# A change to a kernel

A Trainium2 kernel in raw Bass. Each change is traced through the code before it is run; then its result is given, and at the end why.

## The inputs

From the reference program:

~~~python
kernel_name = 'mk_gnn_resnorm_d4_gnn_r8_9f2984'
~~~

The reference program's inputs, by name, type and shape:

~~~text
x: float32 [6250, 64]
src: int32 [200000]
dst: int32 [200000]
edge_attr_16: float32 [200000, 16]
edge_attr_64: float32 [200000, 64]
edge_weight1: float32 [200000, 1]
L0_gnn_u: float32 [1, 64]
L0_gnn_W1: float32 [64, 256]
L0_gnn_b1: float32 [256]
L0_gnn_W2: float32 [256, 64]
L0_gnn_b2: float32 [64]
L1_gnn_u: float32 [16, 1]
L1_gnn_W1: float32 [257, 128]
L1_gnn_b1: float32 [128]
L1_gnn_W2: float32 [128, 64]
L1_gnn_b2: float32 [64]
L1_gnn_gamma: float32 [64]
L1_gnn_beta: float32 [64]
L2_gnn_W1: float32 [128, 64]
L2_gnn_b1: float32 [64]
L2_gnn_W2: float32 [64, 64]
L2_gnn_b2: float32 [64]
L2_gnn_Wg: float32 [64, 64]
L2_gnn_bg: float32 [64]
L3_gnn_W_l: float32 [64, 64]
L3_gnn_b_l: float32 [64]
L3_gnn_W_r: float32 [64, 64]
L3_gnn_b_r: float32 [64]
L3_gnn_W_e: float32 [16, 64]
L3_gnn_att: float32 [4, 16]
L3_gnn_bias: float32 [64]
L3_gnn_gamma: float32 [64]
L3_gnn_beta: float32 [64]
~~~

## The kernel

This version passes the check below. Parts that the changes do not touch are left out, as marked.

~~~python
import itertools
import numpy as np
import concourse.bass as bass
from concourse import mybir
from contextlib import ExitStack
F32 = mybir.dt.float32
I32 = mybir.dt.int32
BF16 = mybir.dt.bfloat16
ALU = mybir.AluOpType
ACT = mybir.ActivationFunctionType
AX = mybir.AxisListType
ds = bass.ds
P = 128
N = 6250
E = 200000
D = 64
H = E // 2
# ... lines 18 to 20 left out
W = 512
C = 4
NG = H // W
TAIL = H - NG * W
AHEAD = 4
LAG = 3
UNROLL = 4
SEARCH_ROWS, SEARCH_KEYS = 35, 65
SR, SC = 64, E // 64
# ... lines 30 to 34 left out
HEADS, HC, ED = 4, 16, 16
LOGN = 18
SF = (1 << LOGN) // P
# ... lines 38 to 40 left out
class Stage(ExitStack):
# ... lines 42 to 44 left out
    def __exit__(self, *what):
        if self.sems and what[0] is None:
# ... lines 47 to 49 left out
class Group:
    def __init__(self, it, base, unroll=UNROLL):
        self.it, self.base, self.unroll = it, base, unroll
        self.n = base if it is None else it * unroll + base
        self.row = self.n * W
        self.w = TAIL if it is None and base == NG else W
        self.p = self.w // C
        self.zero = it is None and base == 0
        self.last = it is None and base == NG
        self.late = it is None and base + LAG > NG
    def slot(self, slots):
        return self.base % slots
    def turn(self, slots):
        return self.base // slots if self.it is None else self.it * (self.unroll // slots) + self.base // slots
def run_ticks(eng, a, b, steps, settled=LAG + AHEAD, unroll=UNROLL):
    def tick(t):
        for lag, step in steps:
            if 0 <= t - lag <= NG:
                step(Group(None, t - lag))
    end = min(b, NG)
    count = max(end - max(a, settled), 0) // unroll
    if count < 2:
        count, end = 0, b
    for t in range(a, end - count * unroll):
        tick(t)
    if count:
        with eng.Fori(0, count) as i:
            it = eng.snap(i)
            for t in range(end - count * unroll, end - (count - 1) * unroll):
                for lag, step in steps:
                    step(Group(it, t - lag, unroll))
        for t in range(end, b):
            tick(t)
def each_group(eng, *steps):
    run_ticks(eng, 0, NG + 1 + max(lag for lag, _ in steps), steps)
def wait_from(eng, sem, value):
    if not isinstance(value, int) or value > 0:
        eng.wait_ge(sem, value)
def snapped(eng, value):
    return value if isinstance(value, int) else eng.snap(value)
def by_edge(table, h, row, width):
    half = table[h * H:(h + 1) * H, :][ds(row, width), :]
    return half.rearrange("(p c) f -> p c f", c=C)
def interleaved(table, row, width):
    return table[ds(row, width), :].rearrange("(p k) f -> p (k f)", k=2 * C)
def both_halves(table, row, width):
    rows = table.rearrange("(h r) f -> r h f", h=2)[ds(row, width), :, :]
    return rows.rearrange("(p c) h f -> p h c f", c=C)
def index_loads(table, ix):
    for h in range(2):
# ... lines 100 to 105 stand in the diff
    return bank[0:q, :].rearrange("q (c p) -> q p c", c=C)[:, 0:g.p, :]
def turn_to_features(nc, bank, by_edges, g, ident, q=P):
    for cc in range(C):
        mm = nc.tensor.transpose(bank[0:q, cc * P:cc * P + g.p], by_edges[0:g.p, cc, :, :].rearrange("p h f -> p (h f)"), ident[0:g.p, 0:g.p])
    return mm
def turn_in_order(nc, bank, by_edges, g, ident):
    for cc in range(C):
        mm = nc.tensor.transpose(by_place(bank, g)[:, :, cc], by_edges[0:g.p, cc, :, :].rearrange("p h f -> p (h f)"), ident[0:g.p, 0:g.p])
    return mm
def turn_to_edges(nc, bank, t, g, ident):
    for cc in range(C):
        mm = nc.tensor.transpose(bank[0:g.p, cc, :], by_place(t, g)[:, :, cc], ident[:, :])
    return mm
def build(nc, x, src, dst, ea16, ea64, ew, w0a, b0a, w0b, b0b, u1, w1a, b1a, w1b, b1b, g1, be1,
          w2a, b2a, w2b, b2b, w2g, b2g, wl, bl, wr, br, we, att, bias3, g3, be3, out):
    ctx = ExitStack()
    with ctx:
        def dram(name, shape, dt):
            return nc.dram_tensor(name, shape, dt, kind="Internal").ap()
        t1 = dram("t1", [E, 2 * D], F32)
        t2 = dram("t2", [E, D], F32)
        t3 = dram("t3", [E, T3], F32)
        tops = dram("tops", [2 * HEADS, H], F32)
        start2 = dram("start2", [E, D], F32)
        start3 = dram("start3", [E, D], F32)
        wsum = dram("wsum", [E, 1], F32)
        srcs_all, dsts_all = (dram(n, [P * SF, 1], I32) for n in ("srcs_all", "dsts_all"))
        srcs, dsts = srcs_all[0:E, :], dsts_all[0:E, :]
# ... lines 134 to 136 left out
        marks = dram("marks", [2, 2, 2, H], BF16)
# ... lines 138 to 140 left out
        def sb(c, name, shape, dt=F32):
            return c.enter_context(nc.sbuf_tensor(f"{name}_{next(serial)}", shape, dt))
        def ps(c, name, shape, dt=F32):
            return c.enter_context(nc.psum_tensor(f"{name}_{next(serial)}", shape, dt))
        def sem(c, name):
            c.sems.append(nc.alloc_semaphore(f"{name}_{next(serial)}"))
            return c.sems[-1]
        X = sb(ctx, "X", [P, NJ, D])
        ident = sb(ctx, "ident", [P, P])
# ... lines 150 to 154 left out
        ix3, ix4 = (sb(ctx, n, [P, NG + 1, 2, C], I32) for n in ("ix3", "ix4"))
        order = [{k: sb(ctx, f"{k}{o}", [P, NJ], dt) for k, dt in
                  (("first", I32), ("last", I32), ("span", F32), ("cnt", F32))} for o in range(2)]
        with Stage(nc) as c:
# ... lines 159 to 163 left out
            with Stage(nc) as cc:
                setup(nc, sb, ps, sem, x, src, dst, X, ident, nid, valid, sel2, si, di, flip,
                      Marks(nc, sb, ps, sem, cc, 0, dst, marks, ident, ew, wsum), ends)
            marks_1 = Marks(nc, sb, ps, sem, c, 1, srcs, marks, ident)
            sort_and_edge_sums(nc, sb, ps, sem, si, di, flip, srcs_all, dsts_all, ends, ends_1, marks_1, blank, src, ix4,
                               ea64, marks, t1, wsum, wn, ident, sel2)
        node_chain(nc, sb, ps, sem, X, order[0], order[1], srcs, nid, ident, prime, t1, (w2a[D:2 * D, :], w2a[0:D, :]), None, tabg[0], tabo[0], start2, tuple(index_loads(dsts, ix3)),
                   (wn, w0a, b0a, w0b, b0b, u1, w1a, b1a, w1b, b1b, g1, be1))
        edges_3(nc, sb, ps, sem, ix3, marks, tabg[0], start2, prime, start3, t2, ident, b2a, w2b, b2b, w2g, b2g)
        node_chain(nc, sb, ps, sem, X, order[1], order[0], dst, nid, ident, prime, t2, (wl, wr), (bl, br), tabg[1], tabo[1], start3)
        lasts = sb(ctx, "lasts", [P, NJ, T3])
        edges_4(nc, sb, ps, sem, ix4, ea16, marks, tabg[1], start3, prime, t3, tops, lasts, ident, sel2, we, att)
        finish_4(nc, sb, ps, sem, X, order[0], t3, tops, lasts, ident, valid, bias3, g3, be3, out)
def node_rows(flat):
    cut = FULLP // 16 * 16
    for a, b in ((0, cut), (cut, FULLP)):
        yield slice(a, b), NJ, flat[a * NJ:b * NJ, :].rearrange("(p j) f -> p j f", j=NJ)
    yield slice(FULLP, FULLP + 1), LASTJ, flat[FULLP * NJ:N, :].rearrange("(p j) f -> p j f", j=LASTJ)
ROW = LOGN - 7
def network():
    for k in range(1, LOGN + 1):
        if k >= ROW:
            yield "sign", k
        if k > ROW:
            yield "turn", k
            for j in range(k - 1, ROW - 1, -1):
                yield "step", k, j - ROW
# ... lines 191 to 201 left out
def setup(nc, sb, ps, sem, x, src, dst, X, ident, nid, valid, sel2, si, di, flip, marks, ends):
    with Stage(nc) as c:
# ... lines 204 to 210 left out
        with nc.Block() as block:
            @block.sync
            def _(sp):
# ... lines 214 to 217 left out
                for t, k in ((si, src), (di, dst)):
                    for part, rows in sort_rows(k):
                        sp.dma_start(t[part, 0:rows.shape[1]], rows).then_inc(pairs_in, 16)
# ... lines 221 to 227 left out
            def _(pool):
                nc.gpsimd.memset(zerop[:, :], 0.0).then_inc(made, 1)
                nc.gpsimd.memset(ones2[:, :], 1.0).then_inc(made, 1)
                nc.gpsimd.iota(nodei[:, :], pattern=[[1, NJ]], base=0, channel_multiplier=NJ).then_inc(made, 1)
                nc.gpsimd.iota(parti[:, :], pattern=[[0, 1]], base=0, channel_multiplier=1).then_inc(made, 1)
# ... lines 233 to 241 left out
            def _(dve):
# ... lines 243 to 251 left out
                for k in range(ROW, LOGN):
                    at = k - ROW + 1
# ... lines 254 to 263 left out
            def _(pe):
                pe.wait_ge(made, 5)
                marks.turn(pe)
def sort_rows(flat):
    full, rest = E // SF, E % SF
# ... lines 269 to 282 left out
def sort_and_edge_sums(nc, sb, ps, sem, si, di, flip, srcs, dsts, ends, ends_1, marks_1, blank, src, ix4, ea64, marks, t1, wsum, wn, ident, sel2):
    steps = list(network())
# ... lines 285 to 290 left out
    with Stage(nc) as c:
# ... lines 292 to 294 left out
        mk = [sb(c, f"mk{i}", [2, 2, W], BF16) for i in range(AHEAD)]
        feat = [sb(c, f"feat{i}", [P, W]) for i in range(2)]
        run = [[sb(c, f"run{k}{i}", [P, W]) for i in range(2)] for k in range(2)]
# ... lines 298 to 303 left out
        ea_in = [sem(c, f"ea_in{i}") for i in range(AHEAD)]
        stored = [sem(c, f"stored{i}") for i in range(2)]
        turned, spread, feats, summed, maxed, rowed, drained = (
            sem(c, n) for n in ("turned", "spread", "feats", "summed", "maxed", "rowed", "drained"))
# ... lines 308 to 320 left out
        with nc.Block() as block:
            @block.sync
            def _(sp):
                def load(g):
                    s, row = g.slot(AHEAD), snapped(sp, g.row)
                    wait_from(sp, spread, g.n - AHEAD + 1)
                    for h in range(2):
                        sp.dma_start(ea[s][0:g.p, :, h, :], by_edge(ea64, h, row, g.w)).then_inc(ea_in[s], 16)
                    sp.dma_start(mk[s][:, :, 0:g.w], marks[0][:, :, ds(row, g.w)]).then_inc(ea_in[s], 16)
                index_rows = list(index_loads(src, ix4))
                sp.wait_ge(blank.cleared, 1)
                for n in range(NG + 1):
                    if n % 16 == 8 and index_rows:
                        to, rows_in = index_rows.pop(0)
                        sp.dma_start(to, rows_in).then_inc(indexed, 16)
# ... lines 336 to 343 left out
            def _(pool):
# ... lines 345 to 363 left out
            def _(dve):
# ... lines 365 to 383 left out
                for i, what in enumerate(steps):
# ... lines 385 to 388 left out
                    else:
                        dve.wait_ge(step, done)
                        if what[0] == "sign":
                            at = what[1] - ROW
                            nc.vector.tensor_scalar(then[:, :], now[:, :], flip[:, at:at + 1], None, ALU.mult).then_inc(step, 1)
# ... lines 394 to 433 left out
            def _(pe):
# ... lines 435 to 456 left out
                def turn_keys(t):
                    pe.wait_ge(step, TURNS[t])
                    now, _ = keys_at(t)
# ... lines 460 to 468 left out
            def _(act):
# ... lines 470 to 482 left out
                def keys_back(t):
                    _, then = keys_at(t)
# ... lines 485 to 491 left out
class Marks:
    def __init__(self, nc, sb, ps, sem, c, o, key, marks, ident, ew=None, wsum=None):
        self.nc, self.o, self.flat, self.marks, self.ident, self.ew, self.wsum = nc, o, key.rearrange("e o -> (e o)"), marks, ident, ew, wsum
# ... lines 495 to 507 left out
    def load(self, sp):
        rows = self.flat.rearrange("(p f) -> p f", f=SC)
        sp.dma_start(self.edge[:, 1:SC + 1], rows).then_inc(self.edges_in, 16)
        with self.nc.allow_non_contiguous_dma(reason="one key of each row"):
            sp.dma_start(self.edge[1:SR, 0:1], rows[0:SR - 1, SC - 1:SC]).then_inc(self.edges_in, 16)
        if self.ew is not None:
            sp.dma_start(self.wt[:, :], self.ew.rearrange("(p f) o -> p (f o)", f=SC)).then_inc(self.w_in, 16)
# ... lines 515 to 549 left out
    def turn(self, pe):
        nc = self.nc
        pe.wait_ge(self.carries, 2)
        nc.tensor.matmul(self.pe1[:, 0:SR], self.wrun[:, SC - 1:SC], self.ident[0:SR, 0:SR], start=True, stop=True)
        nc.tensor.matmul(self.pe1[:, SR:2 * SR], self.wprod[:, SC - 1:SC], self.ident[0:SR, 0:SR], start=True, stop=True).then_inc(self.cturn, 1)
        pe.wait_ge(self.cback, 2)
        nc.tensor.matmul(self.pe2[:, :], self.cscan[:, 0:SR], self.ident[0:1, 0:1], start=True, stop=True).then_inc(self.cturn, 1)
class Ends:
    def __init__(self, nc, sb, ps, sem, c, key, info, nid, rowlast, lent=None):
# ... lines 559 to 567 left out
        self.below1, self.below2, self.below3, self.row, self.upto, self.before = (
            sb(c, n, [P, NJ]) for n in ("below1", "below2", "below3", "row", "upto", "before"))
# ... lines 570 to 572 left out
        self.tops_in, self.lows, self.prefill, self.rows_in, self.keys_in, self.v, self.shifted = (
            sem(c, n) for n in ("tops_in", "lows", "prefill", "rows_in", "keys_in", "v", "shifted"))
    def load(self, sp):
        flat = self.key.rearrange("e o -> (e o)")
        block_last = flat.rearrange("(q s) -> q s", s=KT * KC)[:, KT * KC - 1:KT * KC].rearrange("q o -> o q")
        with self.nc.allow_non_contiguous_dma(reason="the last key of each block"):
            sp.dma_start(self.top[:, 0:KT], block_last.to_broadcast((P, KT))).then_inc(self.tops_in, 16)
            sp.dma_start(self.low[:, :], flat.rearrange("(q r s) -> q r s", r=KT, s=KC)[:, :, KC - 1]).then_inc(self.lows, 16)
# ... lines 581 to 655 left out
        nc.vector.tensor_scalar(info["first"][:, :], self.f1[:, :], float(NONE), None, ALU.add).then_inc(self.v, 1)
        nc.vector.tensor_scalar(info["last"][:, :], self.l2[:, :], float(NONE), None, ALU.add).then_inc(self.v, 1)
class SortedEnds(Ends):
# ... lines 659 to 661 left out
        self.last = sb(c, "last", [P, SF // SORTED_KEYS], I32)
# ... lines 663 to 670 left out
    def load(self, pool):
        pool.wait_ge(self.lows, 32)
        pool.dma_start(self.top[:, 0:SORTED_BLOCKS], self.blocklast[0:SORTED_BLOCKS, :].rearrange("b o -> o b").to_broadcast((P, SORTED_BLOCKS))).then_inc(self.tops_in, 16)
# ... lines 674 to 722 left out
        self.nc, self.zeros = nc, sb(c, "zeros", [P, self.width])
        self.flat = table.rearrange("r f -> (r f)").rearrange("(p n) -> p n", p=P)
# ... lines 725 to 739 left out
def node_chain(nc, sb, ps, sem, X, info, info_next, key, nid, ident, prime, source, weights, biases, tabg, tabo, start, indices=(), mlp=None):
    width = 2 * D if mlp else D
    FEW = 13 if mlp else 0
    NU = len(UNITS)
    with Stage(nc) as c:
# ... lines 745 to 747 left out
        keyi, feature, at, place = (sb(c, n, [P, 1], I32) for n in ("keyi", "feature", "at", "place"))
# ... lines 749 to 754 left out
        cleared, small_in, weights_in, chain, ready, indexed = (sem(c, n) for n in ("cleared", "small_in", "weights_in", "chain", "ready", "indexed"))
        rows_in = [sem(c, f"rows_in{u}") for u in range(NU)]
# ... lines 757 to 786 left out
        with nc.Block() as block:
            @block.sync
            def _(sp):
                sp.dma_start(carry[:, :], source[H - 1:H, :].to_broadcast((P, width))).then_inc(small_in, 16)
                sp.dma_start(keyi[:, :], key[H:H + 1, :].to_broadcast((P, 1))).then_inc(small_in, 16)
                if mlp:
                    sp.dma_start(W1[:, :], w0a).then_inc(weights_in, 16)
                    sp.dma_start(W2[:, :, :], w0b.rearrange("(q p) f -> p q f", q=2)).then_inc(weights_in, 16)
                    with nc.allow_non_contiguous_dma(reason="biases by partition"):
                        sp.dma_start(B1[:, :], b0a.rearrange("(q p) -> p q", q=2)).then_inc(weights_in, 16)
                        sp.dma_start(C1[:, :], column_of(b1a)).then_inc(weights_in, 16)
                        sp.dma_start(VU[:, :], w1a[4 * D:4 * D + 1, :].rearrange("o f -> f o")).then_inc(weights_in, 16)
                    sp.dma_start(UB[:, :], u1[0:1, 0:1].to_broadcast((P, 1))).then_inc(weights_in, 16)
                    with nc.allow_non_contiguous_dma(reason="biases by partition"):
                        sp.dma_start(B2[:, :], column_of(b0b)).then_inc(weights_in, 16)
                        sp.dma_start(C2[:, :], column_of(b1b)).then_inc(weights_in, 16)
                    sp.dma_start(V1a[:, :], w1a[D:3 * D, :]).then_inc(weights_in, 16)
                    sp.dma_start(V1b[0:D, :], w1a[0:D, :]).then_inc(weights_in, 16)
                    sp.dma_start(V1b[D:P, :], w1a[3 * D:4 * D, :]).then_inc(weights_in, 16)
                    sp.dma_start(V2[:, :], w1b).then_inc(weights_in, 16)
                    sp.dma_start(GA[:, :], row_of(g1)).then_inc(weights_in, 16)
                    sp.dma_start(BE[:, :], row_of(be1)).then_inc(weights_in, 16)
# ... lines 809 to 812 left out
                for to, index_rows in indices:
                    sp.dma_start(to, index_rows).then_inc(indexed, 16)
# ... lines 815 to 822 left out
            def _(pool):
                nc.gpsimd.iota(feature[:, :], pattern=[[0, 1]], base=0, channel_multiplier=1).then_inc(placed, 1)
                pool.wait_ge(cleared, 1)
                for u, (a, k) in enumerate(UNITS):
                    for j in range(a, a + k):
                        nc.gpsimd.indirect_dma_start(G[:, j, :], None, source, bass.IndirectOffsetOnAxis(ap=info["last"][:, j:j + 1], axis=0),
                                                     bounds_check=E - 1, oob_is_err=False).then_inc(rows_in[u], 16)
                for u, (a, k) in enumerate(UNITS):
                    pool.wait_ge(rowed, u + 1)
                    for j in range(a, a + k):
                        nc.gpsimd.indirect_dma_start(start, bass.IndirectOffsetOnAxis(ap=info_next["first"][:, j:j + 1], axis=0), rows[:, j, D:2 * D], None,
                                                     bounds_check=E - 1, oob_is_err=False).then_inc(firsts, 16)
# ... lines 835 to 839 left out
            def _(pe):
                def turn(kind, u, columns, rows_of):
                    n, (a, k) = turn_no[kind, u], UNITS[u]
                    wait_from(pe, copies, n - 1)
                    for j in range(k):
                        mm = nc.tensor.transpose(p_turn[n % 2][0:rows_of, j * P:(j + 1) * P], columns(j), ident[:, :])
                    mm.then_inc(turns, 1)
# ... lines 847 to 905 left out
                if mlp:
                    pe.wait_ge(weights_in, 16 * 14)
# ... lines 908 to 917 left out
            def _(act):
                def copy(kind, u, to, rows_of):
                    n, (a, k) = turn_no[kind, u], UNITS[u]
                    act.wait_ge(turns, n + 1)
                    nc.scalar.activation(to[0:rows_of, 0:k * P], p_turn[n % 2][0:rows_of, 0:k * P], ACT.Copy).then_inc(copies, 1)
# ... lines 923 to 985 left out
                if mlp:
                    act.wait_ge(weights_in, 16 * 14)
# ... lines 988 to 995 left out
            def _(dve):
# ... lines 997 to 1043 left out
                def combine(u):
                    a, k = UNITS[u]
                    dve.wait_ge(rows_in[u], 16 * k)
# ... lines 1047 to 1049 left out
                def centre_1(u):
# ... lines 1051 to 1058 left out
                    link(nc.vector.tensor_tensor(v[1][:, 0:k, :], v[0][:, 0:k, :], GA[:, :].unsqueeze(1).to_broadcast((P, k, D)), ALU.mult))
                    link(nc.vector.tensor_tensor(v[0][:, 0:k, :], v[1][:, 0:k, :], BE[:, :].unsqueeze(1).to_broadcast((P, k, D)), ALU.add))
# ... lines 1061 to 1064 left out
                def pooled(u):
                    a, k = UNITS[u]
                    dve.wait_ge(rows_in[u], 16 * k)
# ... lines 1068 to 1080 left out
                def biased_rows(u):
                    a, k = UNITS[u]
                    dve.wait_ge(tabbed, u + 1)
                    nc.vector.tensor_tensor(rows[:, a:a + k, :], p_tab[:, 0:k, :], BIAS[:, :].unsqueeze(1).to_broadcast((P, k, 2 * D)), ALU.add).then_inc(rowed, 1)
                nc.vector.memset(G[:, :, :], 0.0).then_inc(cleared, 1)
                link(nc.vector.memset(eps[:, :], EPS))
                if mlp:
# ... lines 1088 to 1097 left out
                    dve.wait_ge(weights_in, 16 * 14)
# ... lines 1099 to 1105 left out
                    nc.vector.tensor_copy(s_sum[:, 0:1], reset[:, 0:1]).then_inc(ready, 1)
                link(nc.vector.tensor_scalar(atleast[:, :], info["cnt"][:, :], 1.0, None, ALU.max))
                link(nc.vector.reciprocal(per[:, :], atleast[:, :]))
                dve.wait_ge(small_in, 64 + 32 * bool(biases))
                dve.wait_ge(placed, 1)
                nc.vector.tensor_scalar(at[:, :], keyi[:, :], 6, None, ALU.logical_shift_left).then_inc(placed, 1)
                nc.vector.tensor_scalar(feature[:, :], feature[:, :], D - 1, None, ALU.bitwise_and).then_inc(placed, 1)
                dve.wait_ge(placed, 3)
                nc.vector.tensor_tensor(place[:, :], at[:, :], feature[:, :], ALU.bitwise_or).then_inc(placed, 1)
                link(nc.vector.tensor_tensor(SC[:, :, :], per_node(info["span"]), per_feature(carry[:, 0:D]), ALU.mult))
                if mlp:
                    link(nc.vector.tensor_tensor(MC[:, :, :], per_node(reset), per_feature(carry[:, D:2 * D]), ALU.add))
                for t in TICKS:
                    if mlp:
                        due(t, (5, open_0), (6, spread_0), (12, spread_1), (FEW + 1, spread_2), (7, scale_0), (5, centre_0), (FEW + 2, scale_2), (13, centre_1), (7, combine))
                        if t > 1:
                            due(t, (0, z_0))
# ... lines 1123 to 1136 stand in the diff
        p_gate = ps(c, "p_gate", [P, C * P])
        p_first, p_got, p_inter = ([ps(c, f"{n}{i}", [P, C * P]) for i in range(2)] for n in ("p_first", "p_got", "p_inter"))
# ... lines 1139 to 1151 stand in the diff
                sp.wait_ge(zeroed, 2)
                for h in range(2):
                    at = slice(h * D, (h + 1) * D)
                    for t, w in ((W2, w2b), (WG, w2g)):
                        sp.dma_start(t[at, at], w).then_inc(weights_in, 16)
# ... lines 1157 to 1174 stand in the diff
                    s = g.slot(AHEAD)
                    wait_from(pool, turned_got, g.n - AHEAD + 1)
                    for cc in range(C):
                        for h in range(2):
                            nc.gpsimd.indirect_dma_start(got[s][0:g.p, cc, h, :], None, tabg,
                                                         bass.IndirectOffsetOnAxis(ap=ix[0:g.p, g.n, h, cc:cc + 1], axis=0)).then_inc(got_in[s], 16)
                for n in range(NG + 1):
                    gather(Group(None, n))
            @block.tensor
            def _(pe):
                pe.wait_ge(weights_in, 160)
                nc.tensor.transpose(p_gate[:, 0:P], W2[:, :], ident[:, :]).then_inc(folds, 1)
                pe.wait_ge(folded, 1)
                nc.tensor.matmul(p_inter[0][:, 0:P], W2T[:, :], WG[:, :], start=True, stop=True)
                nc.tensor.matmul(p_inter[1][:, 0:1], WG[:, :], B2[:, :], start=True, stop=True).then_inc(folds, 1)
                pe.wait_ge(folded, 3)
                def interact(g):
                    s = g.slot(2)
                    pe.wait_ge(relued, g.n + 1)
                    wait_from(pe, summed, g.n - 1)
                    nc.tensor.matmul(p_inter[s][:, 0:g.w], W2[:, :], hid[s][:, 0:g.w], start=True, stop=True).then_inc(mixed, 1)
                    wait_from(pe, gates, g.n)
                    nc.tensor.matmul(p_gate[:, 0:g.w], WF[:, :], hid[s][:, 0:g.w], start=True, stop=True).then_inc(scored, 1)
                def turn_back(g):
                    s = g.slot(2)
                    pe.wait_ge(summed, g.n + 1)
# ... lines 1201 to 1210 stand in the diff
                    wait_from(pe, added, g.n - 1)
                    turn_in_order(nc, p_got[g.slot(2)], got[s], g, ident).then_inc(turned_got, 1)
                each(pe, (3, interact), (5, turn_back), (0, first_rows), (1, gathered_rows))
            @block.scalar
            def _(act):
                act.wait_ge(weights_in, 160)
                def gates_of(g):
                    s = g.slot(2)
                    act.wait_ge(scored, g.n + 1)
                    wait_from(act, products, g.n - 1)
                    nc.scalar.activation(gate[s][:, 0:g.w], p_gate[:, 0:g.w], ACT.Sigmoid, bias=BF[:, 0:1]).then_inc(gates, 1)
                def to_rows(g):
                    s = g.slot(2)
                    act.wait_ge(rowed, g.n + 1)
                    wait_from(act, stored[s], 16 * g.turn(2))
                    nc.scalar.activation(rows[s][0:g.p, :, :, :].rearrange("p h c f -> p c h f"),
                                         p_out[0:g.p, :, :].rearrange("p c (h f) -> p c h f", h=2), ACT.Copy).then_inc(drained, 1)
                    act.wait_ge(drained, g.n + 1)
                    act.dma_start(both_halves(t2, g.row, g.w), rows[s][0:g.p, :, :, :].rearrange("p h c f -> p h (c f)")).then_inc(stored[s], 16)
# ... lines 1230 to 1234 left out
                act.wait_ge(folded, 3)
                each(act, (3, gates_of), (5, to_rows), (1, relu))
                for s in range(2):
                    act.wait_ge(stored[s], 16 * ((NG + 2 - s) // 2))
            @block.vector
            def _(dve):
                nc.vector.memset(W2[:, :], 0.0).then_inc(zeroed, 1)
                nc.vector.memset(WG[:, :], 0.0).then_inc(zeroed, 1)
                nc.vector.memset(zeros[:, :], 0.0).then_inc(blank, 1)
                dve.wait_ge(folds, 1)
                nc.vector.tensor_copy(W2T[:, :], p_gate[:, 0:P]).then_inc(folded, 1)
                dve.wait_ge(folds, 2)
                nc.vector.tensor_copy(WF[:, :], p_inter[0][:, 0:P]).then_inc(folded, 1)
                nc.vector.tensor_tensor(BF[:, :], p_inter[1][:, 0:1], BG[:, :], ALU.add).then_inc(folded, 1)
                def multiply(g):
                    s = g.slot(2)
                    dve.wait_ge(gates, g.n + 1)
                    dve.wait_ge(mixed, g.n + 1)
# ... lines 1253 to 1271 stand in the diff
                    dve.wait_ge(owned, g.n + 1)
                    dve.wait_ge(turned_got, g.n + 1)
                    wait_from(dve, relued, g.n - 1)
                    nc.vector.tensor_tensor(pre[s][:, 0:g.w], own[s][:, 0:g.w], p_got[s][:, 0:g.w], ALU.add).then_inc(added, 1)
                each(dve, (4, multiply), (4, accumulate), (0, spread), (1, add))
def edges_4(nc, sb, ps, sem, ix, ea16, marks, tabg, start, prime, t3, tops, lasts, ident, sel2, we, att):
    R = 2 * HEADS
    with Stage(nc) as c:
        WE, AT = sb(c, "WE", [2 * ED, P]), sb(c, "AT", [P, P])
        AV = sb(c, "AV", [P, 1])
        blocks = [sb(c, f"blocks{i}", [P, P]) for i in range(3)]
        first, got = ([sb(c, f"{n}{i}", [P, C, 2, D]) for i in range(AHEAD)] for n in ("first", "got"))
        ea = [sb(c, f"ea{i}", [P, C, 2, ED]) for i in range(AHEAD)]
        mk = [sb(c, f"mk{i}", [P, W], BF16) for i in range(AHEAD)]
        rs = [sb(c, f"rs{i}", [2, W], BF16) for i in range(AHEAD)]
        own, fifth, act_in, logit, expo, decay, run, den = (
            [sb(c, f"{n}{i}", [P, W]) for i in range(2)] for n in ("own", "fifth", "act_in", "logit", "expo", "decay", "run", "den"))
        theirs = [sb(c, f"theirs{i}", [P, W]) for i in range(4)]
        eat = [sb(c, f"eat{i}", [2 * ED, W]) for i in range(2)]
        top = [sb(c, f"top{i}", [P, 1 + W]) for i in range(2)]
        rows = [sb(c, f"rows{i}", [P, 2, C, T3]) for i in range(2)]
        p_first, p_got, p_reset, p_small, p_pre, p_out = (
            ps(c, n, [P, C * P]) for n in ("p_first", "p_got", "p_reset", "p_small", "p_pre", "p_out"))
        p_logit = [ps(c, f"p_logit{i}", [P, C * P]) for i in range(2)]
        zeroed, made, weights_in = (sem(c, n) for n in ("zeroed", "made", "weights_in"))
        first_in, got_in, mk_in = ([sem(c, f"{n}{i}") for i in range(AHEAD)] for n in ("first_in", "got_in", "mk_in"))
        stored, tops_out = ([sem(c, f"{n}{i}") for i in range(2)] for n in ("stored", "tops_out"))
        (resets, turned_first, turned_ea, turned_got, featured, gotten, summed_ea, owned, added, leaked, scored,
         logits, fifthed, carried, maxed, lefts, shifted, falls, grown, decayed, weighted, summed, dens, rowed, smalls, drained, drained_small) = (
            sem(c, n) for n in ("resets", "turned_first", "turned_ea", "turned_got", "featured", "gotten", "summed_ea",
                                "owned", "added", "leaked", "scored", "logits", "fifthed", "carried", "maxed", "lefts", "shifted", "falls", "grown",
                                "decayed", "weighted", "summed", "dens", "rowed", "smalls", "drained", "drained_small"))
        with nc.Block() as block:
            @block.sync
            def _(sp):
                sp.wait_ge(zeroed, 1)
                for h in range(2):
                    sp.dma_start(WE[h * ED:(h + 1) * ED, h * D:(h + 1) * D], we).then_inc(weights_in, 16)
                    with nc.allow_non_contiguous_dma(reason="the heads' vectors by partition"):
                        sp.dma_start(AV[h * D:(h + 1) * D, :], column_of(att.rearrange("a f -> (a f)"))).then_inc(weights_in, 16)
                def load(g):
                    s, row, pairs = g.slot(AHEAD), snapped(sp, g.row), snapped(sp, g.row * 2)
                    wait_from(sp, resets, g.n - AHEAD + 1)
                    wait_from(sp, owned, g.n - AHEAD + 1)
                    sp.dma_start(first[s][0:g.p, :, :, :].rearrange("p c h f -> p (c h f)"), interleaved(start, pairs, 2 * g.w)).then_inc(first_in[s], 16)
                    for h in range(2):
                        sp.dma_start(ea[s][0:g.p, :, h, :], by_edge(ea16, h, row, g.w)).then_inc(first_in[s], 16)
                        sp.dma_start(mk[s][h * D:(h + 1) * D, 0:g.w], marks[0][h, 0:1, ds(row, g.w)].to_broadcast((D, g.w))).then_inc(mk_in[s], 16)
                    sp.dma_start(rs[s][:, 0:g.w], marks[0][:, 1, ds(row, g.w)]).then_inc(first_in[s], 16)
                def store_top(g):
                    s = g.slot(2)
                    sp.wait_ge(maxed, g.n + 1)
                    sp.dma_start(tops[:, ds(snapped(sp, g.row), g.w)], top[s][0:P:HC, 1:1 + g.w]).then_inc(tops_out[s], 16)
                each_group(sp, (0, load), (5, store_top))
                for s in range(2):
                    sp.wait_ge(tops_out[s], 16 * ((NG + 2 - s) // 2))
            @block.gpsimd
            def _(pool):
                nc.gpsimd.memset(blocks[0][:, :], 1.0).then_inc(made, 1)
                pool.wait_ge(made, 1)
                nc.gpsimd.affine_select(out=blocks[1][:, :].rearrange("p (r f) -> p r f", r=R), in_=blocks[0][:, :].rearrange("p (r f) -> p r f", r=R),
                                        compare_op=ALU.is_ge, fill=0.0, base=0, pattern=[[-HC, R], [0, HC]], channel_multiplier=1).then_inc(made, 1)
                pool.wait_ge(made, 2)
                nc.gpsimd.affine_select(out=blocks[2][:, :].rearrange("p (r f) -> p r f", r=R), in_=blocks[1][:, :].rearrange("p (r f) -> p r f", r=R),
                                        compare_op=ALU.is_ge, fill=0.0, base=HC - 1, pattern=[[HC, R], [0, HC]], channel_multiplier=-1).then_inc(made, 1)
                def gather(g):
                    s = g.slot(AHEAD)
                    wait_from(pool, turned_got, g.n - AHEAD + 1)
                    for cc in range(C):
# ... lines 1341 to 1343 left out
                for n in range(NG + 1):
                    gather(Group(None, n))
            @block.tensor
            def _(pe):
                pe.wait_ge(weights_in, 64)
                pe.wait_ge(zeroed, 2)
                def turn_back(g):
                    pe.wait_ge(summed, g.n + 1)
                    wait_from(pe, drained, g.n)
                    turn_to_edges(nc, p_out[:, :].rearrange("p (c q) -> p c q", c=C), run[g.slot(2)], g, ident).then_inc(rowed, 1)
                def first_rows(g):
                    s = g.slot(AHEAD)
                    pe.wait_ge(first_in[s], 64 * g.turn(AHEAD) + 64)
                    wait_from(pe, owned, g.n)
                    turn_in_order(nc, p_first, first[s], g, ident).then_inc(turned_first, 1)
# ... lines 1359 to 1363 left out
                def gathered_rows(g):
                    s = g.slot(AHEAD)
                    pe.wait_ge(got_in[s], 128 * g.turn(AHEAD) + 128)
# ... lines 1367 to 1375 left out
                def small_back(g):
# ... lines 1377 to 1381 left out
                    turn_to_edges(nc, p_small[:, :].rearrange("p (c q) -> p c q", c=C), den[g.slot(2)], g, ident).then_inc(smalls, 1)
                def score(g):
                    pe.wait_ge(leaked, g.n + 1)
                    wait_from(pe, summed, g.n - 1)
                    nc.tensor.matmul(p_logit[g.slot(2)][:, 0:g.w], AT[:, :], act_in[g.slot(2)][:, 0:g.w], start=True, stop=True).then_inc(scored, 1)
                    wait_from(pe, falls, g.n)
                    nc.tensor.matmul(p_reset[:, 0:g.w], sel2[:, :], rs[g.slot(AHEAD)][:, 0:g.w], start=True, stop=True).then_inc(resets, 1)
                each_group(pe, (2, score), (1, add_edge_terms), (0, first_rows), (3, turn_back), (3, small_back), (0, gathered_rows), (0, edge_rows))
            @block.scalar
            def _(act):
# ... lines 1392 to 1404 left out
                def exps(g):
# ... lines 1406 to 1408 left out
                    if not g.last:
                        wait_from(act, lefts, g.n)
                        nc.scalar.activation(top[1 - s][:, 0:1], top[s][:, W:W + 1], ACT.Copy).then_inc(carried, 1)
                    act.wait_ge(falls, g.n + 1)
                    wait_from(act, summed, g.n - 1)
                    nc.scalar.activation(decay[s][:, 0:g.w], expo[s][:, 0:g.w], ACT.Exp).then_inc(decayed, 1)
                def to_rows(g):
                    s = g.slot(2)
                    wait_from(act, stored[s], 16 * g.turn(2))
# ... lines 1418 to 1424 left out
                def store(g):
                    s = g.slot(2)
                    act.wait_ge(drained_small, g.n + 1)
                    act.dma_start(both_halves(t3, g.row, g.w), rows[s][0:g.p, :, :, :].rearrange("p h c f -> p h (c f)")).then_inc(stored[s], 16)
# ... lines 1429 to 1432 left out
                act.wait_ge(zeroed, 4)
                each_group(act, (2, exps), (1, fifths), (3, to_rows), (3, store), (0, their_rows), (0, edge_rows), (1, keep_logits))
                for s in range(2):
                    act.wait_ge(stored[s], 16 * ((NG + 2 - s) // 2))
            @block.vector
            def _(dve):
                nc.vector.memset(WE[:, :], 0.0).then_inc(zeroed, 1)
                dve.wait_ge(weights_in, 64)
                dve.wait_ge(made, 3)
                nc.vector.tensor_scalar(AT[:, :], blocks[2][:, :], AV[:, 0:1], None, ALU.mult).then_inc(zeroed, 1)
                for t in rows:
                    nc.vector.memset(t[:, :, :, D + HEADS:T3], 0.0).then_inc(zeroed, 1)
                nc.vector.memset(top[0][:, 0:1], NEG).then_inc(zeroed, 1)
                nc.vector.memset(lasts[:, :, :], 0.0).then_inc(zeroed, 1)
                dve.wait_ge(zeroed, 6)
                def maximum(g):
                    s = g.slot(2)
                    wait_from(dve, tops_out[s], 16 * g.turn(2))
# ... lines 1451 to 1454 left out
                    nc.vector.tensor_tensor_scan(top[s][:, 1:1 + g.w], p_reset[:, 0:g.w], logit[s][:, 0:g.w],
                                                 NEG if g.zero else top[1 - s][:, W:W + 1], ALU.add, ALU.max).then_inc(maxed, 1)
# ... lines 1457 to 1465 left out
                def spread(g):
                    s = g.slot(2)
                    dve.wait_ge(mk_in[g.slot(AHEAD)], 32 * g.turn(AHEAD) + 32)
                    dve.wait_ge(turned_first, g.n + 1)
                    wait_from(dve, owned, g.n)
                    wait_from(dve, added, g.n - 1)
                    nc.vector.tensor_tensor_scan(own[s][:, 0:g.w], mk[g.slot(AHEAD)][:, 0:g.w], p_first[:, 0:g.w],
                                                 prime[:, 0:1] if g.zero else own[1 - s][:, W - 1:W], ALU.mult, ALU.add).then_inc(owned, 1)
                def attend(g):
# ... lines 1475 to 1477 left out
                    nc.vector.tensor_tensor(p_pre[:, 0:g.w], own[s][:, 0:g.w], p_pre[:, 0:g.w], ALU.add).then_inc(added, 1)
# ... lines 1479 to 1483 left out
                def accumulate(g):
# ... lines 1485 to 1489 left out
                    nc.vector.tensor_tensor_scan(den[s][:, 0:g.w], decay[s][:, 0:g.w], p_logit[s][:, 0:g.w],
                                                 0.0 if g.zero else den[1 - s][:, W - 1:W], ALU.mult, ALU.add).then_inc(dens, 1)
# ... lines 1492 to 1495 left out
                    wait_from(dve, summed, g.n)
                    nc.vector.tensor_tensor_scan(run[s][:, 0:g.w], decay[s][:, 0:g.w], p_logit[s][:, 0:g.w],
                                                 0.0 if g.zero else run[1 - s][:, W - 1:W], ALU.mult, ALU.add).then_inc(summed, 1)
# ... lines 1499 to 1501 left out
def finish_4(nc, sb, ps, sem, X, info, t3, tops, rows, ident, valid, bias3, g3, be3, out):
    NU = len(PARTS)
    cut = PARTS[SPLIT][0]
    with Stage(nc) as c:
# ... lines 1506 to 1510 left out
        part, mean, square_mean, inner, var, sd, rs = (sb(c, n, [P, D]) for n in ("part", "mean", "square_mean", "inner", "var", "sd", "rs"))
        ones, fmax, spanned = sb(c, "ones", [P, P]), sb(c, "fmax", [P, HEADS]), sb(c, "spanned", [P, 1])
        base, where = sb(c, "base", [HEADS, 1], I32), sb(c, "where", [HEADS, 1], I32)
# ... lines 1514 to 1522 left out
        rows_in = [sem(c, f"rows_in{u}") for u in range(NU)]
        ys, total, centred, squared, added, spread, rooted, scaled_up, gelus, zs, q2s, spreads, roots, done = (
            sem(c, n) for n in ("ys", "total", "centred", "squared", "added", "spread", "rooted", "scaled_up", "gelus", "zs", "q2s", "spreads", "roots", "done"))
        with nc.Block() as block:
            @block.sync
            def _(sp):
                sp.dma_start(carry[:, 0:D + HEADS], t3[H - 1:H, 0:D + HEADS].to_broadcast((P, D + HEADS))).then_inc(small_in, 16)
                with nc.allow_non_contiguous_dma(reason="the heads' maxima where the first half ends"):
                    sp.dma_start(carry[:, D + HEADS:T3], tops[0:HEADS, H - 1:H].rearrange("a o -> o a").to_broadcast((P, HEADS))).then_inc(small_in, 16)
# ... lines 1532 to 1540 left out
            def _(pool):
                nc.gpsimd.iota(base[:, :], pattern=[[0, 1]], base=(HEADS - 1) * H, channel_multiplier=H).then_inc(based, 1)
                for u, (a, k) in enumerate(PARTS):
                    for j in range(a, a + k):
                        nc.gpsimd.indirect_dma_start(rows[:, j, :], None, t3, bass.IndirectOffsetOnAxis(ap=info["last"][:, j:j + 1], axis=0),
                                                     bounds_check=E - 1, oob_is_err=False).then_inc(rows_in[u], 16)
                    if u == 0:
                        pool.wait_ge(placed, 2)
                        nc.gpsimd.indirect_dma_start(final[:, :], None, tops.rearrange("a r -> (a r)").rearrange("(n o) -> n o", o=1),
                                                     bass.IndirectOffsetOnAxis(ap=where[:, :], axis=0),
                                                     bounds_check=2 * HEADS * H - 1, oob_is_err=False).then_inc(final_in, 16)
            @block.tensor
            def _(pe):
# ... lines 1554 to 1556 left out
                nc.tensor.matmul(p_final[:, :], final[:, 0:1].to_broadcast((HEADS, P)), ident[0:HEADS, 0:HEADS], start=True, stop=True).then_inc(turned, 1)
# ... lines 1558 to 1565 left out
            def _(act):
# ... lines 1567 to 1595 left out
            def _(dve):
# ... lines 1597 to 1658 left out
                link(nc.vector.tensor_copy(ends[:, :], info["last"][:, :]))
# ... lines 1660 to 1738 left out
~~~

## The check

Each version is built for the chip and then run in the instruction-level simulator with its race detector on. The run must end, and the outputs must be finite and agree with the reference within bounds. A version can fail by a data race, a semaphore race, a deadlock, NaN or inf, wrong values, a read of memory that it has not written, or a refusal by the build. The simulator fills memory that was never written with NaN and refuses most reads of bytes that still belong to an earlier tile. The race detector takes semaphore waits and drains, with what follows from them, as order. Queue order serves between TensorE's matmuls and transposes, except in the row-tile case below; on another engine it does not order a compute instruction's write after an earlier compute instruction's read, whatever the distance. It also counts as data races, when nothing orders them, two engines on one PSUM bank and 32-partition quadrant, reads included; two matmuls from different row tiles of one tiling mode into one bank and quadrant; and two Pool instructions in which different Q7 cores both read or both write the same 16 partitions, the cores being counted from each operand's start partition. A wait on an engine's compute instruction covers its earlier compute instructions. Most reads of SBUF or PSUM bytes last written under another tensor's name are refused, padding included.

## Change 1, to the kernel above

~~~diff
--- before.py
+++ after.py
@@ -100,6 +100,17 @@
         half = table[h * H:(h + 1) * H, :]
         yield ix[:, 0:NG, h, :], half[0:NG * W, :].rearrange("(g p c) o -> p g (c o)", p=P, c=C)
         yield ix[0:TAIL // C, NG, h, :], half[NG * W:H, :].rearrange("(p c) o -> p (c o)", c=C)
+def batches(size):
+    for b in range(-(-(NG + 1) // size)):
+        yield b, range(size * b, min(size * (b + 1), NG + 1))
+def rows_of(table, groups):
+    a, full = groups[0] * W, sum(1 for n in groups if n < NG)
+    if full:
+        yield slice(0, P), slice(0, full), table[2 * a:2 * (a + full * W), :].rearrange("(g p k) f -> p g (k f)", p=P, k=2 * C)
+    if groups[-1] == NG:
+        yield slice(0, TAIL // C), full, table[2 * NG * W:2 * H, :].rearrange("(p k) f -> p (k f)", k=2 * C)
+def width_of(groups):
+    return sum(TAIL if n == NG else W for n in groups)
 def by_place(t, g):
     return t[:, 0:g.w].rearrange("q (p c) -> q p c", c=C)
 def by_block(bank, g, q=P):
@@ -1123,14 +1134,15 @@
                     else:
                         due(t, (FEW + 1, spread_2), (FEW + 5, biased_rows), (FEW + 2, scale_2), (FEW, pooled))
 def edges_3(nc, sb, ps, sem, ix, marks, tabg, start, prime, next_start, t2, ident, b2a, w2b, b2b, w2g, b2g):
-    MARKS, LAGS, ROUND = 8, 5, 8
+    PAIR, MARKS, LAGS, ROUND = 2, 8, 5, 8
+    BLANK = E * D // P // 50
     with Stage(nc) as c:
-        zeros = sb(c, "zeros", [P, 2 * C * D])
+        zeros = sb(c, "zeros", [P, BLANK])
         blank, blanked = sem(c, "blank"), sem(c, "blanked")
         W2, WG, W2T, WF = (sb(c, n, [P, P]) for n in ("W2", "WG", "W2T", "WF"))
         B1, B2, BG, BF = (sb(c, n, [P, 1]) for n in ("B1", "B2", "BG", "BF"))
-        first = [sb(c, f"first{i}", [P, C, 2, D]) for i in range(AHEAD)]
-        mk = [sb(c, f"mk{i}", [P, W], BF16) for i in range(MARKS)]
+        first = [sb(c, f"first{i}", [P, PAIR, C, 2, D]) for i in range(AHEAD)]
+        mk = [sb(c, f"mk{i}", [P, MARKS * W], BF16) for i in range(2)]
         got = [sb(c, f"got{i}", [P, C, 2, D]) for i in range(AHEAD)]
         own, pre, hid, gate, run = ([sb(c, f"{n}{i}", [P, W]) for i in range(2)] for n in ("own", "pre", "hid", "gate", "run"))
         rows = [sb(c, f"rows{i}", [P, 2, C, D]) for i in range(2)]
@@ -1139,13 +1151,13 @@
         p_out = ps(c, "p_out", [P, C, P])
         zeroed, weights_in, folds, folded = (sem(c, n) for n in ("zeroed", "weights_in", "folds", "folded"))
         first_in, got_in = ([sem(c, f"{n}{i}") for i in range(AHEAD)] for n in ("first_in", "got_in"))
-        mk_in = [sem(c, f"mk_in{i}") for i in range(MARKS)]
+        mk_in = [sem(c, f"mk_in{i}") for i in range(2)]
         stored = [sem(c, f"stored{i}") for i in range(2)]
         (turned_first, turned_got, owned, added, relued, mixed, scored, gates, products, summed, rowed, drained) = (
             sem(c, n) for n in ("turned_first", "turned_got", "owned", "added", "relued", "mixed",
                                 "scored", "gates", "products", "summed", "rowed", "drained"))
         def each(eng, *steps):
-            run_ticks(eng, 0, NG + 1 + max(lag for lag, _ in steps), steps, MARKS + LAGS, ROUND)
+            run_ticks(eng, 0, NG + 1 + max(lag for lag, _ in steps), steps, 2 * MARKS + LAGS, 2 * ROUND)
         with nc.Block() as block:
             @block.sync
             def _(sp):
@@ -1157,18 +1169,28 @@
                     with nc.allow_non_contiguous_dma(reason="biases by partition"):
                         for t, b in ((B1, b2a), (B2, b2b), (BG, b2g)):
                             sp.dma_start(t[at, :], column_of(b)).then_inc(weights_in, 16)
-                def load(g):
-                    s, m, row, pairs = g.slot(AHEAD), g.slot(MARKS), snapped(sp, g.row), snapped(sp, g.row * 2)
-                    wait_from(sp, summed, g.n - MARKS + 1)
+                def load_marks(b, groups):
+                    a, w = groups[0] * W, width_of(groups)
+                    wait_from(sp, summed, groups[0] - MARKS)
                     for h in range(2):
-                        at = slice(h * D, (h + 1) * D)
-                        sp.dma_start(mk[m][at, 0:g.w], marks[1][h, 0:1, ds(row, g.w)].to_broadcast((D, g.w))).then_inc(mk_in[m], 16)
-                    wait_from(sp, turned_first, g.n - AHEAD + 1)
-                    sp.dma_start(first[s][0:g.p, :, :, :].rearrange("p c h f -> p (c h f)"), interleaved(start, pairs, 2 * g.w)).then_inc(first_in[s], 16)
-                    sp.dma_start(interleaved(next_start, pairs, 2 * g.w), zeros[0:g.p, :]).then_inc(blanked, 16)
+                        sp.dma_start(mk[b % 2][h * D:(h + 1) * D, 0:w], marks[1][h, 0:1, a:a + w].to_broadcast((D, w))).then_inc(mk_in[b % 2], 16)
+                def load_first(b, groups):
+                    s, pieces = b % AHEAD, list(rows_of(start, groups))
+                    wait_from(sp, turned_first, groups[0] - PAIR * (AHEAD - 1))
+                    for part, at, rows_in in pieces:
+                        to = first[s][part, at, :, :, :]
+                        to = to.rearrange("p g c h f -> p g (c h f)") if isinstance(at, slice) else to.rearrange("p c h f -> p (c h f)")
+                        sp.dma_start(to, rows_in).then_inc(first_in[s], 16)
+                flat = next_start.rearrange("r f -> (r f)").rearrange("(p n) -> p n", p=P)
                 sp.wait_ge(blank, 1)
-                each(sp, (0, load))
-                sp.wait_ge(blanked, 16 * (NG + 1))
+                for b, groups in batches(PAIR):
+                    if groups[0] % MARKS == 0:
+                        load_marks(groups[0] // MARKS, range(groups[0], min(groups[0] + MARKS, NG + 1)))
+                    load_first(b, groups)
+                    if b % 2 == 0 or b == 97:
+                        k = b // 2 + b % 2
+                        sp.dma_start(flat[:, k * BLANK:(k + 1) * BLANK], zeros[:, :]).then_inc(blanked, 16)
+                sp.wait_ge(blanked, 16 * 50)
             @block.gpsimd
             def _(pool):
                 def gather(g):
@@ -1201,10 +1223,10 @@
                     wait_from(pe, drained, g.n)
                     turn_to_edges(nc, p_out, run[s], g, ident).then_inc(rowed, 1)
                 def first_rows(g):
-                    s = g.slot(AHEAD)
-                    pe.wait_ge(first_in[s], 16 * g.turn(AHEAD) + 16)
+                    s = g.slot(PAIR * AHEAD) // PAIR
+                    pe.wait_ge(first_in[s], 16 * g.turn(PAIR * AHEAD) + (32 if g.it is None and g.base // PAIR == NG // PAIR else 16))
                     wait_from(pe, owned, g.n - 1)
-                    turn_in_order(nc, p_first[g.slot(2)], first[s], g, ident).then_inc(turned_first, 1)
+                    turn_in_order(nc, p_first[g.slot(2)], first[s][:, g.slot(PAIR), :, :, :], g, ident).then_inc(turned_first, 1)
                 def gathered_rows(g):
                     s = g.slot(AHEAD)
                     pe.wait_ge(got_in[s], 128 * g.turn(AHEAD) + 128)
@@ -1253,19 +1275,21 @@
                     nc.vector.scalar_tensor_tensor(out=p_inter[s][:, 0:g.w], in0=p_inter[s][:, 0:g.w], scalar=B2[:, 0:1], in1=gate[s][:, 0:g.w],
                                                    op0=ALU.add, op1=ALU.mult).then_inc(products, 1)
                 def spread(g):
-                    s, m = g.slot(2), g.slot(MARKS)
-                    dve.wait_ge(mk_in[m], 32 * g.turn(MARKS) + 32)
+                    s, m = g.slot(2), g.slot(2 * MARKS) // MARKS
+                    at = g.slot(MARKS) * W
+                    dve.wait_ge(mk_in[m], 32 * g.turn(2 * MARKS) + 32)
                     dve.wait_ge(turned_first, g.n + 1)
                     wait_from(dve, owned, g.n)
                     wait_from(dve, added, g.n - 1)
-                    nc.vector.tensor_tensor_scan(own[s][:, 0:g.w], mk[m][:, 0:g.w], p_first[s][:, 0:g.w],
+                    nc.vector.tensor_tensor_scan(own[s][:, 0:g.w], mk[m][:, at:at + g.w], p_first[s][:, 0:g.w],
                                                  prime[:, 0:1] if g.zero else own[1 - s][:, W - 1:W], ALU.mult, ALU.add).then_inc(owned, 1)
                 def accumulate(g):
                     s = g.slot(2)
                     dve.wait_ge(products, g.n + 1)
                     wait_from(dve, summed, g.n)
                     wait_from(dve, rowed, g.n - 1)
-                    nc.vector.tensor_tensor_scan(run[s][:, 0:g.w], mk[g.slot(MARKS)][:, 0:g.w], p_inter[s][:, 0:g.w],
+                    at = g.slot(MARKS) * W
+                    nc.vector.tensor_tensor_scan(run[s][:, 0:g.w], mk[g.slot(2 * MARKS) // MARKS][:, at:at + g.w], p_inter[s][:, 0:g.w],
                                                  0.0 if g.zero else run[1 - s][:, W - 1:W], ALU.mult, ALU.add).then_inc(summed, 1)
                 def add(g):
                     s = g.slot(2)
~~~

### Trace

1. Hunks in order.
- Helpers `batches`, `rows_of`, `width_of` are added. They are pure indexing over groups and a DRAM table.
- edges_3 allocations: `zeros` becomes [P, BLANK], `first` holds PAIR groups per slot, and `mk` becomes two tiles of 8 groups.
- `mk_in` shrinks to two semaphores. `each` passes settled = 2*8+5 = 21 and unroll = 16.
- The SP body becomes plain Python loops: `load_marks`, `load_first`, and fifty blanking DMAs on `blanked`.
- PE `first_rows`: new slot, new wait on `first_in`, new operand.
- DVE `spread` and `accumulate`: new `mk` indices and a new `mk_in` wait.

2. Constants: H = 100000, NG = 195, TAIL = 100000 - 99840 = 160, giving 40 partitions for the tail. There are 196 groups, so `batches(2)` yields b = 0..97, and batch 97 is groups 194 and 195.

3. Allocation. `first` goes from 8 to 16 KiB, `mk` from 8 to 16 KiB, `zeros` from 2048 to 8000 bytes. The growth is about 22 KiB. The visible tiles of this stage come to roughly 75 KiB, with X and the index tiles some 25 KiB more. The full total cannot be formed because lines are left out, but nothing printed approaches the roughly 208 KiB limit.

4. Blanking. BLANK = 200000*64/128/50 = 2000. `flat` is [128, 100000]. The condition `b % 2 == 0 or b == 97` gives b = 0, 2, ..., 96, so k = 0..48, and b = 97 gives k = 48 + 1 = 49. That makes fifty disjoint slices that cover start3. `sp.wait_ge(blanked, 16 * 50)` matches fifty DMAs. `zeros` is written by `nc.vector.memset(zeros[:, :], 0.0).then_inc(blank, 1)`, and `sp.wait_ge(blank, 1)` stands before the loop. This part closes.

5. `rows_of`. For b = 0: a = 0, full = 2, table rows 0:2048, arranged as p = 128, g = 2, k = 8; the target is first[0][:, 0:2] viewed as [128, 2, 512]. Shapes agree. For b = 97: full = 1, so one piece covers rows 198656:199680 into index 0, and a second piece covers rows 199680:200000 (320 = 40 * 8) into first[1][0:40, 1]. The integer index drops a dimension, and the other rearrange branch handles that. So every batch makes one DMA except batch 97, which makes two on the same `first_in[1]`.

6. Does reuse of a `first` slot wait for its readers? Batch b overwrites groups groups[0]-8 and groups[0]-7. The wait is `turned_first >= groups[0] - 6`, which counts group groups[0]-7 as transposed. For b = 4 the value is 2, and groups 0 and 1 are done. Closed by `wait_from(sp, turned_first, groups[0] - PAIR * (AHEAD - 1))`.

7. `mk` reuse and counts. Load b = 2 (groups 16..23) goes to mk[0] after summed >= 8, which covers `accumulate(7)` and the earlier `spread(7)` on the same engine. The last load is b = 24, groups 192..195, w = 3*512 + 160 = 1696, ending at 100000. For group 195: slot(16) = 3, m = 0, at = 1536, and the wait is 32*12 + 32 = 416. mk[0] has had 13 loads of 32, which is 416. In the loop, turn(16) = it*1 + base//16, consistent because unroll is 16. Each wait needs both halves' DMAs, and the next load on that semaphore is held back by `summed`. This closes.

8. Deadlock? SP at group 16 waits for summed = 8, reached on DVE tick 11, which needs first rows only up to about group 11 and marks of batches 0 and 1. Both were issued earlier, so SP cannot be stuck there. At group 24 it waits for summed = 16, needing groups up to 20 or so, all issued. No cycle.

9. `first_rows` in general. s = slot(8)//2 equals b % 4, and turn(8) equals b // 4. For group 0 the wait is 16 with one DMA. For group 100 (b = 50, s = 2, turn 12) the wait is 208; batches 2, 6, ..., 50 are 13 DMAs, which is 208. The operand `first[s][:, g.slot(PAIR), :, :, :]` is [P, C, 2, D], as `turn_in_order` expects.

10. Batch 97 has a special value: `(32 if g.it is None and g.base // PAIR == NG // PAIR else 16)`. Are groups 194 and 195 both outside the Fori? On PE, `run_ticks` is called with b = 196 + 5 = 201, so end = min(201, 195) = 195. Then count = (195 - 21)//16 = 10, and the loop covers ticks 195 - 160 = 35 through 194. `first_rows` has lag 0, so tick 194 runs inside the loop: it = 9, base = 35 + 15 = 50, n = 9*16 + 50 = 194. There `g.it` is not None, so the 32 is not taken.

11. Following that instance. slot(8) = 50 % 8 = 2, s = 1. turn(8) = 9*2 + 50//8 = 24. The wait is 16*24 + 16 = 400. Earlier batches on `first_in[1]` are 1, 5, ..., 93, which is 24 DMAs, or 384. Batch 97 then adds 16 from the full piece and 16 from the tail piece, reaching 416. Group 195 has it None and base 195, so it waits for 416 correctly. Only group 194 waits for 400.

12. Can the tail piece help meet 400? Both DMAs are issued back to back by SP with no wait between them, once turned_first reaches 188, so both can be in flight. The Trainium skill's DMA page says a DMA's semaphore climbs as its engines finish, that a DMA issued from SP or ACT (HWDGE) on k engines has the issuer post 16 - k at once, and that two DMAs in flight on one semaphore can satisfy a wait before the first has landed. The tail has 40 partitions, so by that page's rule k is 10 and 6 increments arrive early. The wait of 400 can be met by a mixture, and the transpose of group 194 may read first[1][:, 0] before its rows land. No other wait on PE orders it: `owned >= 193` concerns an earlier group.

13. The rest. `accumulate` uses the same `mk` tile and offset as `spread`, whose `mk_in` wait came earlier on DVE. The unchanged steps use slots 2 and 4, which divide 16. The smallest looped base is 35 - 5 = 30, beyond any lag. These close.

14. Weighing. The only fault found is the wait for 400 on `first_in[1]` at group 194, which two concurrent DMAs' increments can meet. It is in the code on every schedule. The values would probably come out right when DMAs land in order, so the expected report is a semaphore race. A data race on first[1] is the same defect seen from the memory side and ranks second.

Verdict before the run: it fails with a semaphore race (chance of passing: 6 in 100).

### Result

The version failed with a semaphore race.

~~~text
SemaphoreRace: PE (I-16342) waits for semaphore $107 first_in1_350 >= 400, which can be met by SP (I-10231) (incremented it to 400) and also by SP (I-10232) (incremented it to 416): on hardware the wait may pass after either.
~~~

## Trying a fix

Steps 10 to 12 found this: PE's group 194 waits in the loop for `first_in1_350` >= 400. SP (I-10231) and (I-10232) are batch 97's full and tail pieces, reaching 400 and 416. The tail piece needs its own semaphore, keeping the loop's wait uniform.

~~~diff
--- before.py
+++ after.py
@@ -1153,4 +1153,5 @@
         first_in, got_in = ([sem(c, f"{n}{i}") for i in range(AHEAD)] for n in ("first_in", "got_in"))
         mk_in = [sem(c, f"mk_in{i}") for i in range(2)]
+        tail_in = sem(c, "tail_in")
         stored = [sem(c, f"stored{i}") for i in range(2)]
         (turned_first, turned_got, owned, added, relued, mixed, scored, gates, products, summed, rowed, drained) = (
@@ -1181,5 +1182,5 @@
                         to = first[s][part, at, :, :, :]
                         to = to.rearrange("p g c h f -> p g (c h f)") if isinstance(at, slice) else to.rearrange("p c h f -> p (c h f)")
-                        sp.dma_start(to, rows_in).then_inc(first_in[s], 16)
+                        sp.dma_start(to, rows_in).then_inc(first_in[s] if isinstance(at, slice) else tail_in, 16)
                 flat = next_start.rearrange("r f -> (r f)").rearrange("(p n) -> p n", p=P)
                 sp.wait_ge(blank, 1)
@@ -1225,5 +1226,7 @@
                 def first_rows(g):
                     s = g.slot(PAIR * AHEAD) // PAIR
-                    pe.wait_ge(first_in[s], 16 * g.turn(PAIR * AHEAD) + (32 if g.it is None and g.base // PAIR == NG // PAIR else 16))
+                    pe.wait_ge(first_in[s], 16 * g.turn(PAIR * AHEAD) + 16)
+                    if g.last:
+                        pe.wait_ge(tail_in, 16)
                     wait_from(pe, owned, g.n - 1)
                     turn_in_order(nc, p_first[g.slot(2)], first[s][:, g.slot(PAIR), :, :, :], g, ident).then_inc(turned_first, 1)
~~~

Each batch now adds exactly 16 to its `first_in` semaphore, so 400 on `first_in[1]` means that the full piece of batch 97 has landed. Group 195 alone reads the tail piece, and `g.last` makes it wait for `tail_in` at 16. One semaphore is added where the change removed six. A deadlock is unlikely, since SP issues both pieces together. The remaining risk is a fault elsewhere that the first report hid; the `mk_in` and `blanked` counts close. Chance of passing: 90 in 100.

The patched version passed the check.

The pass confirms that counting the tail piece on `tail_in` removes the reported race and that the check finds no other fault behind it; the patched version was not run on a chip. The patch cures the fault. Both loads of batch 97 can still be in flight together, and no part of the change is given up. The printed counts for `mk_in` and `blanked` show no other place to mend.

## Why change 1 failed

The deciding rule is the message's, and the Trainium skill's DMA page states its ground: a wait on a semaphore shared by two DMAs in flight can pass before the earlier has landed, since the later one's increments fill the count. By that page a chip could be harmed too, with stale rows for group 194 (not run). Before the change each group had one DMA on its `first_in` semaphore, with a `turned_first` wait before each reuse.

The trace in hindsight. Steps 10 to 12 decided it, and they hold. Step 3 rested on left-out lines for the total space, and the result shows that the build went through. The data race that step 14 ranks second is the same defect, and the patched version lacks it, since group 194's wait there counts full pieces only. The counts of steps 4, 6, 7 and 9 recount correctly; the patched version keeps the lines of steps 4, 6 and 7, and rewrites the wait of step 9 with the same value for every group but 195, which waits for 400 there and for 16 on `tail_in`.

To carry over. When a change merges loads into batches, check each batch, the last above all, for a second DMA on the same semaphore, and work out for each reader, including one inside the hardware loop, whether its wait value can be reached by increments that the wait does not count. It is safe where those are ordered after the wait or after the increments that it counts.
